# A change to a kernel

A Trainium2 kernel in Tile for eight cores. Each change is traced through the code before it is run; then its result is given, and at the end why.

## The inputs

From the reference program:

~~~python
kernel_name = 'mk_adaln_d1_jaxref_r4_33bfbf'
~~~

The reference program's inputs, by name, type and shape, before any split over the cores:

~~~text
L0_attn_x: bfloat16 [2, 2048, 512]
L0_attn_w_qkv: bfloat16 [1536, 512]
L0_attn_w_swiglu: bfloat16 [4096, 512]
L0_attn_w_out: bfloat16 [512, 2048]
L0_ffn_gate_w: bfloat16 [512, 8]
L0_ffn_w1: bfloat16 [8, 512, 256]
L0_ffn_b1: bfloat16 [8, 256]
L0_ffn_w2: bfloat16 [8, 256, 512]
L0_ffn_b2: bfloat16 [8, 512]
L0_ffn_shared_w1: bfloat16 [512, 512]
L0_ffn_shared_b1: bfloat16 [512]
L0_ffn_shared_w2: bfloat16 [512, 512]
L0_ffn_shared_b2: bfloat16 [512]
L0_c: bfloat16 [2, 512]
L0_wmod: bfloat16 [512, 3072]
~~~

## The kernel

This version passes the check below.

~~~python
import numpy as np
import concourse.bass as bass
import concourse.tile as tile
from concourse import mybir
from concourse.masks import make_identity
from concourse.libnrt import PhysicalAddress, get_dma_mask_from_physical, logical_to_physical_core_id
from contextlib import ExitStack
BF = mybir.dt.bfloat16
F32 = mybir.dt.float32
AF = mybir.ActivationFunctionType
OP = mybir.AluOpType
EPS = 1.1920929e-07
GROUPS = [list(range(8))]
ALL = ("core_a", "core_b", "hbm")
def input_shard_spec():
    return {
        "L0_attn_x": ("core_a", ("core_b", "hbm"), None),
        "L0_attn_w_swiglu": (ALL, None),
        "L0_attn_w_out": (None, ALL),
        "L0_wmod": (None, ALL),
    }
def kernel(tc, ins, outs):
    nc = tc.nc
    out = outs[0]
    x = ins["L0_attn_x"][:]
    c = ins["L0_c"][:]
    w_qkv = ins["L0_attn_w_qkv"][:]
    w_sw = ins["L0_attn_w_swiglu"][:]
    w_out = ins["L0_attn_w_out"][:]
    wmod = ins["L0_wmod"][:]
    gate_w = ins["L0_ffn_gate_w"][:]
    w1 = ins["L0_ffn_w1"][:]
    b1 = ins["L0_ffn_b1"][:]
    w2 = ins["L0_ffn_w2"][:]
    b2 = ins["L0_ffn_b2"][:]
    sw1 = ins["L0_ffn_shared_w1"][:]
    sb1 = ins["L0_ffn_shared_b1"][:]
    sw2 = ins["L0_ffn_shared_w2"][:]
    sb2 = ins["L0_ffn_shared_b2"][:]
    pid = nc.sync.partition_id()
    tab = np.zeros((8, 128, 9), np.float32)
    for p in range(8):
        tab[p, :, 8] = p // 4
        for r in range(8):
            if r // 4 == p // 4 and r < p:
                tab[p, :, r] = 1.0
    tab_d = nc.inline_tensor(tab, name="core_tab")
    gb_d = nc.dram_tensor("gate_rows", [8, 128], F32)
    gt_d = nc.dram_tensor("expert_gates", [2, 8, 256], BF)
    with ExitStack() as st:
        st.enter_context(tc.manual_schedule(engines={mybir.EngineType.PE, mybir.EngineType.Pool, mybir.EngineType.DVE, mybir.EngineType.Activation}))
        cp = st.enter_context(tc.tile_pool(name="const", bufs=1))
        wp = st.enter_context(tc.tile_pool(name="work", bufs=2))
        pp = st.enter_context(tc.tile_pool(name="psum", bufs=2, space=bass.MemoryType.PSUM))
        def mm_tile(shape=(128, 512), name="mm"):
            return pp.tile(list(shape), F32, name=name, tag="mm", bufs=6)
        def tp_tile(name="tp"):
            return pp.tile([128, 8, 128], BF, name=name, tag="tp", bufs=2)
        crow = cp.tile([2, 512], BF, name="crow")
        nc.scalar.dma_start(crow[:], c)
        qn_kv = cp.tile([128, 512], BF, name="qn_kv")
        qn_q = cp.tile([64, 512], BF, name="qn_q")
        wq_v = w_qkv.rearrange("(t r c) d -> t r c d", t=3, r=8)
        wm = cp.tile([128, 4, 384], BF, name="wm")
        nc.scalar.dma_start(wm[:], wmod.rearrange("(k p) n -> p k n", p=128))
        for t in (1, 2):
            nc.sync.dma_start(qn_kv[(t - 1) * 64:t * 64, :], wq_v[t, bass.ds(pid, 1), :, :].rearrange("o c d -> (o c) d"))
        xs = cp.tile([128, 4, 512], BF, name="xs")
        nc.scalar.dma_start(xs[:, 0, :], x[0, 0:128, :])
        ctab = cp.tile([128, 9], F32, name="ctab")
        nc.sync.dma_start(ctab[:], tab_d[bass.ds(pid, 1), :, :].rearrange("o a b -> (o a) b"))
        for t in range(1, 4):
            nc.sync.dma_start(xs[:, t, :], x[0, t * 128:(t + 1) * 128, :])
        nc.sync.dma_start(qn_q[:], wq_v[0, bass.ds(pid, 1), :, :].rearrange("o c d -> (o c) d"))
        sw_nat = cp.tile([128, 4, 512], BF, name="sw_nat", tag="S")
        wo_nat = cp.tile([128, 4, 256], BF, name="wo_nat")
        ident = cp.tile([128, 128], BF, name="ident")
        make_identity(nc, ident[:])
        ones = cp.tile([128, 128], BF, name="ones")
        nc.vector.memset(ones[:], 1.0)
        zeros = cp.tile([128, 512], BF, name="zeros")
        nc.vector.memset(zeros[:], 0.0)
        onef = cp.tile([128, 1], F32, name="onef")
        nc.vector.memset(onef[:], 1.0)
        mhalf = cp.tile([128, 1], F32, name="mhalf")
        nc.vector.memset(mhalf[:], -0.5)
        tri = cp.tile([128, 128], BF, name="tri")
        nc.gpsimd.affine_select(out=tri[:], in_=ones[:], compare_op=OP.is_ge, fill=0.0,
                                base=0, pattern=[[1, 128]], channel_multiplier=-1)
        identf = cp.tile([128, 128], F32, name="identf")
        warm = mm_tile(name="warm")
        def warm_pe(n):
            for _ in range(n):
                nc.tensor.matmul(warm[:], lhsT=zeros[:, 0:128], rhs=zeros[:], start=True, stop=True)
        def rsqrt(dst, src):
            nc.gpsimd.tensor_tensor(out=dst, in0=src, in1=mhalf[:].to_broadcast([128, src.shape[1]]), op=OP.pow)
        mymod = cp.tile([128, 6], F32, name="mymod")
        everym = cp.tile([128, 8, 6], F32, name="everym")
        my_k = cp.tile([128, 4, 64], BF, name="my_k")
        my_v = cp.tile([128, 4, 64], BF, name="my_v")
        my_q = cp.tile([128, 4, 64], BF, name="my_q")
        wkT = cp.tile([128, 8, 4, 64], BF, name="wkT", tag="K0")
        wvT = cp.tile([128, 8, 4, 64], BF, name="wvT", tag="K1")
        wqT = cp.tile([128, 8, 4, 64], BF, name="wqT", tag="K2")
        my_ws = [cp.tile([128, 4, 128], BF, name=f"my_ws{i}") for i in range(4)]
        wsT = [cp.tile([128, 8, 4, 128], BF, name=f"wsT{i}", tag=f"A{i}") for i in range(4)]
        my_wo = [cp.tile([128, 512], BF, name=f"my_wo{j}") for j in range(2)]
        woT = [cp.tile([128, 8, 512], BF, name=f"woT{j}") for j in range(2)]
        mine = cp.tile([128, 8], F32, name="mine")
        every = cp.tile([128, 8, 8], F32, name="every")
        def ln_stats(mv, src):
            bs = wp.tile([128, 6], F32, name="bs", bufs=4)
            nc.vector.bn_stats(out=bs[:], in_=src)
            nc.vector.bn_aggr(out=mv, in_=bs[:])
        def ln_apply(dst_bf, src, mv, rs):
            nc.vector.tensor_scalar(out=dst_bf, in0=src, scalar1=mv[:, 0:1], scalar2=rs, op0=OP.subtract, op1=OP.mult)
        def layernorm_tile(src, dst_bf):
            mv = wp.tile([128, 2], F32, name="mv", bufs=4)
            ln_stats(mv[:], src)
            rs = wp.tile([128, 1], F32, name="rs", bufs=4)
            nc.vector.tensor_scalar(out=rs[:], in0=mv[:, 1:2], scalar1=1e-5, scalar2=None, op0=OP.add)
            rsqrt(rs[:], rs[:])
            ln_apply(dst_bf, src, mv, rs[:])
        modc = cp.tile([128, 24], F32, name="modc")
        hT = cp.tile([128, 4, 512], BF, name="hT")
        def transpose_mod(xn, t, ln, dstT, eng):
            tp = tp_tile("tpx")
            for d in range(4):
                nc.tensor.transpose(tp[:, d, :], xn[:, d * 128:(d + 1) * 128], ident[:])
            sh, scl = 12 * ln, 12 * ln + 4
            for d in range(4):
                dst = dstT[:, d, t * 128:(t + 1) * 128]
                if eng == 0:
                    nc.vector.tensor_scalar(out=dst, in0=tp[:, d, :], scalar1=modc[:, scl + d:scl + d + 1],
                                            scalar2=modc[:, sh + d:sh + d + 1], op0=OP.mult, op1=OP.add)
                else:
                    nc.scalar.activation(dst, tp[:, d, :], AF.Identity,
                                         scale=modc[:, scl + d:scl + d + 1], bias=modc[:, sh + d:sh + d + 1])
        cs = ExitStack()
        cc = cs.enter_context(tc.collective(replica_groups=GROUPS, shared_outs=[everym[:], wkT[:], wvT[:], wqT[:], *[w[:] for w in wsT], *[w[:] for w in woT], every[:]], sems=11))
        sems = list(cc.sems)
        def send(dst, src, pat):
            s = sems.pop(0)
            inc = cc.remote_dma_broadcast_einops(dst, src, remote_sem=s, repeat=pat)
            cc.wait_inc(s, inc, acquire=[dst])
        cps = mm_tile((128, 8), "cps")
        warm_pe(2)
        for k in range(4):
            nc.tensor.matmul(cps[:, 2 * k:2 * k + 2], lhsT=crow[:, k * 128:(k + 1) * 128], rhs=ident[0:2, 0:2], start=True, stop=True)
        ce = cp.tile([128, 8], F32, name="ce")
        nc.scalar.activation(ce[:], cps[:], AF.Exp, scale=-1.0)
        nc.vector.tensor_scalar(out=ce[:], in0=ce[:], scalar1=1.0, scalar2=None, op0=OP.add)
        nc.vector.reciprocal(ce[:], ce[:])
        sc = cp.tile([128, 4, 2], BF, name="sc")
        nc.vector.tensor_tensor(out=sc[:].rearrange("p a b -> p (a b)"), in0=cps[:], in1=ce[:], op=OP.mult)
        mps = mm_tile((128, 3, 2), "mps")
        warm_pe(3)
        for i in range(3):
            for k in range(4):
                nc.tensor.matmul(mps[:, i, :], lhsT=wm[:, k, i * 128:(i + 1) * 128], rhs=sc[:, k, :], start=(k == 0), stop=(k == 3))
        nc.scalar.activation(mymod[:].rearrange("p (b i) -> p i b", i=3), mps[:], AF.Copy)
        send(everym[:], mymod[:], "R p f -> S p R f")
        warm_pe(1)
        mv1 = cp.tile([128, 4, 2], F32, name="mv1")
        rs1 = cp.tile([128, 4], F32, name="rs1")
        xns = []
        def ln1_stats(t0, t1):
            for t in range(t0, t1):
                ln_stats(mv1[:, t, :], xs[:, t, :])
            nc.vector.tensor_scalar(out=rs1[:, t0:t1], in0=mv1[:, t0:t1, 1], scalar1=1e-5, scalar2=None, op0=OP.add)
        def ln1_apply(t):
            xn = wp.tile([128, 512], BF, name="xn", bufs=4)
            ln_apply(xn[:], xs[:, t, :], mv1[:, t, :], rs1[:, t:t + 1])
            xns.append(xn)
        def send_w(dst, src):
            send(dst[:].rearrange("p r k c -> p r (k c)"), src[:].rearrange("p k c -> p (k c)"), "R p f -> S p R f")
        tp = tp_tile("tpk")
        for d in range(4):
            nc.tensor.transpose(tp[:, d, :], qn_kv[:, d * 128:(d + 1) * 128], ident[:])
        ln1_stats(0, 1)
        nc.vector.tensor_copy(my_k[:], tp[:, 0:4, 0:64])
        send_w(wkT, my_k)
        rsqrt(rs1[:, 0:1], rs1[:, 0:1])
        nc.vector.tensor_copy(my_v[:], tp[:, 0:4, 64:128])
        send_w(wvT, my_v)
        warm_pe(3)
        tp = tp_tile("tpq")
        for d in range(4):
            nc.tensor.transpose(tp[:, d, 0:64], qn_q[:, d * 128:(d + 1) * 128], ident[0:64, 0:64])
        nc.scalar.activation(my_q[:], tp[:, 0:4, 0:64], AF.Copy, scale=-1.0)
        warm_pe(1)
        ln1_stats(1, 2)
        ln1_apply(0)
        rsqrt(rs1[:, 1:2], rs1[:, 1:2])
        send_w(wqT, my_q)
        for dst in (sw_nat[0:1, 0, 0:1], wo_nat[0:1, 0, 0:1]):
            nc.gpsimd.memset(dst, 0.0)
        nc.sync.dma_start(sw_nat[:], w_sw.rearrange("(a p) d -> p a d", p=128))
        nc.sync.dma_start(wo_nat[:], w_out.rearrange("(a p) f -> p a f", p=128))
        mdif = cp.tile([128, 24], F32, name="mdif")
        mdv = mdif[:].rearrange("p (r i) -> p r i", i=3)
        nc.vector.tensor_tensor(out=mdv, in0=everym[:, :, 3:6], in1=everym[:, :, 0:3], op=OP.subtract)
        nc.vector.scalar_tensor_tensor(out=modc[:].rearrange("p (r i) -> p r i", i=3), in0=mdv, scalar=ctab[:, 8:9],
                                       in1=everym[:, :, 0:3], op0=OP.mult, op1=OP.add)
        mod2 = modc[:].rearrange("p (l a) -> p l a", l=2)
        nc.vector.tensor_scalar(out=mod2[:, :, 4:8], in0=mod2[:, :, 4:8], scalar1=1.0, scalar2=None, op0=OP.add)
        hsq = cp.tile([128, 4, 512], BF, name="hsq", tag="E")
        def h_sq(t):
            tok = slice(t * 128, (t + 1) * 128)
            nc.vector.tensor_tensor(out=hsq[:, :, tok], in0=hT[:, :, tok], in1=hT[:, :, tok], op=OP.mult)
        def ws_transpose(i):
            tp = tp_tile("tps")
            for d in range(4):
                nc.tensor.transpose(tp[:, d, :], sw_nat[:, i, d * 128:(d + 1) * 128], ident[:])
            nc.vector.tensor_copy(my_ws[i][:], tp[:, 0:4, :])
        ln1_apply(1)
        ln1_stats(2, 3)
        rsqrt(rs1[:, 2:3], rs1[:, 2:3])
        transpose_mod(xns[0], 0, 0, hT, 0)
        transpose_mod(xns[1], 1, 0, hT, 1)
        warm_pe(1)
        ln1_apply(2)
        h_sq(0)
        ln1_stats(3, 4)
        rsqrt(rs1[:, 3:4], rs1[:, 3:4])
        h_sq(1)
        epsq = cp.tile([128, 4], F32, name="epsq")
        kst = cp.tile([128, 4, 2], F32, name="kst")
        qst = cp.tile([128, 4], F32, name="qst")
        ssqs = cp.tile([128, 8], F32, name="ssqs")
        w_sb = cp.tile([128, 4, 512], BF, name="w_sb", tag="F")
        wv_sb = cp.tile([128, 4, 512], BF, name="wv_sb", tag="G")
        eq_sb = cp.tile([128, 4, 512], BF, name="eq_sb", tag="S")
        def proj(part, t):
            ps = mm_tile(name="qkv")
            for d in range(4):
                rhs = (wqT, wkT, wvT)[part][:, :, d, :]
                nc.tensor.matmul(ps[:].rearrange("p (a b) -> p a b", a=8), lhsT=hT[:, d, t * 128:(t + 1) * 128], rhs=rhs,
                                 start=(d == 0), stop=(d == 3))
            return ps
        def sum_sq(ps, idx):
            junk = wp.tile([128, 512], BF, name="junk", tag="bft", bufs=4)
            nc.scalar.activation(junk[:], ps[:], AF.Square, scale=512.0 ** -0.5, accum_out=ssqs[:, idx:idx + 1])
        kps = []
        msp = mm_tile((128, 4), "msp")
        def k_exp(t):
            nc.scalar.activation(w_sb[:, t, :], kps[t][:], AF.Exp, scale=kst[:, t, 1:2])
        def k_proj(t):
            kps.append(proj(1, t))
            for d in range(4):
                nc.tensor.matmul(msp[:, t:t + 1], lhsT=hsq[:, d, t * 128:(t + 1) * 128], rhs=ones[:, 0:1], start=(d == 0), stop=(d == 3))
            nc.vector.tensor_scalar(out=kst[:, t, 0:1], in0=msp[:, t:t + 1], scalar1=1.0 / 512, scalar2=EPS, op0=OP.mult, op1=OP.add)
            nc.vector.tensor_scalar(out=epsq[:, t:t + 1], in0=kst[:, t, 0:1], scalar1=EPS, scalar2=None, op0=OP.mult)
            sum_sq(kps[t], t)
            nc.vector.tensor_tensor(out=kst[:, t, 1:2], in0=ssqs[:, t:t + 1], in1=epsq[:, t:t + 1], op=OP.add)
            rsqrt(kst[:, t, :], kst[:, t, :])
        k_proj(0)
        transpose_mod(xns[2], 2, 0, hT, 0)
        ln1_apply(3)
        h_sq(2)
        k_proj(1)
        k_exp(0)
        transpose_mod(xns[3], 3, 0, hT, 0)
        h_sq(3)
        k_proj(2)
        ws_transpose(0)
        send_w(wsT[0], my_ws[0])
        k_exp(1)
        k_proj(3)
        ws_transpose(1)
        send_w(wsT[1], my_ws[1])
        k_exp(2)
        k_exp(3)
        tot = mm_tile((128, 2, 4, 4), "tot")
        def totals(i, src, t):
            for b in range(4):
                nc.tensor.matmul(tot[:, i, b, t:t + 1], lhsT=src[:, t, b * 128:(b + 1) * 128], rhs=ones[:, 0:1], start=True, stop=True)
        qps = []
        def q_proj(t):
            qps.append(proj(0, t))
        def q_norm(t):
            sum_sq(qps[t], 4 + t)
            nc.vector.tensor_scalar(out=qst[:, t:t + 1], in0=ssqs[:, 4 + t:5 + t], scalar1=epsq[:, t:t + 1], scalar2=1.0 if t < 2 else 4.0, op0=OP.add, op1=OP.mult)
            rsqrt(qst[:, t:t + 1], qst[:, t:t + 1])
        def q_stats(t):
            q_proj(t)
            q_norm(t)
        def q_sigmoid(t):
            th = wp.tile([128, 512], F32, name="th", tag="f32t", bufs=3)
            nc.scalar.activation(th[:], qps[t][:], AF.Tanh, scale=qst[:, t:t + 1])
            nc.gpsimd.tensor_scalar(out=eq_sb[:, t, :], in0=th[:], scalar1=-0.5, scalar2=0.5, op0=OP.mult, op1=OP.add)
        def q_exp(t):
            nc.scalar.activation(eq_sb[:, t, :], qps[t][:], AF.Exp, scale=qst[:, t:t + 1])
        gB = cp.tile([128, 2, 512], F32, name="gB")
        gcol = cp.tile([128, 2, 4], F32, name="gcol")
        gabs = cp.tile([128, 2, 4], F32, name="gabs")
        grow = cp.tile([8, 128], F32, name="grow")
        gsrc = mod2[:, :, 8:12]
        nc.vector.scalar_tensor_tensor(out=gabs[:], in0=gsrc, scalar=-1.0, in1=gsrc, op0=OP.mult, op1=OP.max)
        nc.vector.tensor_scalar(out=gabs[:], in0=gabs[:], scalar1=0.25, scalar2=2.0, op0=OP.max, op1=OP.mult)
        nc.vector.tensor_scalar(out=gcol[:], in0=gsrc, scalar1=0.0, scalar2=0.5, op0=OP.is_ge, op1=OP.subtract)
        nc.vector.tensor_tensor(out=gcol[:], in0=gcol[:], in1=gabs[:], op=OP.mult)
        nc.vector.tensor_copy(identf[:], ident[:])
        for t in range(4):
            ps = proj(2, t)
            nc.vector.scalar_tensor_tensor(out=wv_sb[:, t, :], in0=ps[:], scalar=kst[:, t, 0:1], in1=w_sb[:, t, :], op0=OP.mult, op1=OP.mult)
            if t < 2:
                ws_transpose(t + 2)
                if t == 0:
                    send_w(wsT[2], my_ws[2])
        gps = mm_tile((8, 128), "gps")
        nc.tensor.matmul(gps[:], lhsT=gcol[:].rearrange("p a b -> p (a b)"), rhs=identf[:], start=True, stop=True)
        nc.vector.tensor_copy(grow[:], gps[:])
        nc.sync.dma_start(gb_d[:, :], grow[:])
        nc.sync.dma_start(gB[:].rearrange("p l (a b) -> p (l a) b", a=4), gb_d[:, :].unsqueeze(0).to_broadcast([128, 8, 128]))
        for i, src in ((0, w_sb), (1, wv_sb)):
            for t in range(4):
                totals(i, src, t)
        nc.vector.tensor_reduce(out=mine[:], in_=tot[:].rearrange("p i b t -> p (i b) t"), axis=mybir.AxisListType.X, op=OP.add)
        send(every[:], mine[:], "R p f -> S p R f")
        q_stats(0)
        q_stats(1)
        q_exp(0)
        q_exp(1)
        send_w(wsT[3], my_ws[3])
        tots = cp.tile([128, 2, 4, 4], F32, name="tots")
        nc.vector.tensor_copy(tots[:], tot[:])
        pre = cp.tile([128, 4, 2, 4], F32, name="pre")
        nc.vector.memset(pre[:, 0], 0.0)
        nc.vector.memset(pre[:, 0, 0], 1e-6)
        for t in range(3):
            nc.vector.tensor_tensor(out=pre[:, t + 1], in0=pre[:, t], in1=tots[:, :, :, t], op=OP.add)
        def wo_transpose(j):
            tp = tp_tile("tpo")
            for d in range(4):
                nc.tensor.transpose(tp[:, d, :], wo_nat[:, d, j * 128:(j + 1) * 128], ident[:])
            nc.scalar.activation(my_wo[j][:].rearrange("p (a b) -> p a b", a=4), tp[:, 0:4, :], AF.Copy)
            send(woT[j][:], my_wo[j][:], "R p f -> S p R f")
        gw = cp.tile([128, 4, 8], BF, name="gw")
        nc.sync.dma_start(gw[:], gate_w.rearrange("(k p) e -> p k e", p=128))
        brow = cp.tile([20, 128], BF, name="brow")
        nc.sync.dma_start(brow[0:16, :], b1.rearrange("e (a b) -> (e a) b", a=2))
        nc.sync.dma_start(brow[16:20, :], sb1.rearrange("(a b) -> a b", a=4))
        b2s = cp.tile([128, 512], BF, name="b2s")
        nc.gpsimd.memset(b2s[:], 0.0)
        nc.sync.dma_start(b2s[0:8, :], b2)
        nc.sync.dma_start(b2s[8:9, :], sb2.rearrange("(o d) -> o d", o=1))
        sws = cp.tile([128, 2, 4, 512], BF, name="sws")
        w1s = cp.tile([128, 8, 4, 256], BF, name="w1s")
        w2s = cp.tile([128, 8, 2, 512], BF, name="w2s")
        def load_moe():
            for dst in (sws[0:1, 0, 0, 0:1], w1s[0:1, 0, 0, 0:1], w1s[0:1, 4, 0, 0:1], sws[0:1, 1, 0, 0:1], w2s[0:1, 0, 0, 0:1], w2s[0:1, 4, 0, 0:1]):
                nc.gpsimd.memset(dst, 0.0)
            nc.sync.dma_start(sws[:, 0, :, :], sw1.rearrange("(k p) h -> p k h", p=128))
            for e in range(0, 8, 4):
                nc.sync.dma_start(w1s[:, e:e + 4, :, :].rearrange("p e k h -> p (e k) h"), w1[e:e + 4].rearrange("e (k p) h -> p (e k) h", p=128))
            nc.sync.dma_start(sws[:, 1, :, :], sw2.rearrange("(k p) h -> p k h", p=128))
            for e in range(0, 8, 4):
                nc.sync.dma_start(w2s[:, e:e + 4, :, :].rearrange("p e k h -> p (e k) h"), w2[e:e + 4].rearrange("e (k p) h -> p (e k) h", p=128))
        yT = cp.tile([128, 4, 512], BF, name="yT", tag="E")
        crs = cp.tile([128, 8, 8], F32, name="crs")
        crb = cp.tile([128, 8], F32, name="crb")
        car = cp.tile([128, 4, 2, 4], F32, name="car")
        def carries():
            nc.vector.tensor_tensor(out=crs[:], in0=every[:], in1=ctab[:, 0:8].unsqueeze(2).to_broadcast([128, 8, 8]), op=OP.mult)
            nc.vector.tensor_reduce(out=crb[:], in_=crs[:].rearrange("p r f -> p f r"), axis=mybir.AxisListType.X, op=OP.add)
            nc.vector.tensor_tensor(out=car[:].rearrange("p t i b -> p t (i b)"), in0=pre[:].rearrange("p t i b -> p t (i b)"),
                                    in1=crb[:].unsqueeze(1).to_broadcast([128, 4, 8]), op=OP.add)
        def cum(src, t):
            ps = mm_tile((128, 4, 128), name="cum")
            for b in range(4):
                nc.tensor.matmul(ps[:, b, :], lhsT=src[:, t, b * 128:(b + 1) * 128], rhs=tri[:], start=True, stop=True)
            return ps
        dens = cp.tile([128, 4, 4, 128], F32, name="dens", tag="H")
        def eq_transpose(t):
            tp = tp_tile("tpe")
            for b in range(4):
                nc.tensor.transpose(tp[:, b, :], eq_sb[:, t, b * 128:(b + 1) * 128], ident[:])
            return tp
        def y_den(ps, t, b):
            nc.vector.scalar_tensor_tensor(out=dens[:, t, b, :], in0=ps[:, b, :], scalar=car[:, t, 0, b:b + 1], in1=dens[:, t, b, :], op0=OP.add, op1=OP.mult)
        def y_num(ps, t, b, out):
            nc.vector.scalar_tensor_tensor(out=out, in0=ps[:, b, :], scalar=car[:, t, 1, b:b + 1], in1=dens[:, t, b, :], op0=OP.add, op1=OP.mult)
        late = {}
        def y_piece(tb):
            t, b = tb
            if b == 0:
                cw, cv = cum(w_sb, t), cum(wv_sb, t)
                for bb in range(4):
                    nc.scalar.activation(dens[:, t, bb, :], cw[:, bb, :], AF.Identity, bias=car[:, t, 0, bb:bb + 1])
                late[t] = cv, eq_transpose(t)
            nc.vector.reciprocal(dens[:, t, b, :], dens[:, t, b, :])
            y_num(late[t][0], t, b, dens[:, t, b, :])
            if b == 3:
                nc.vector.tensor_tensor(out=yT[:, :, t * 128:(t + 1) * 128], in0=dens[:, t], in1=late[t][1][:, 0:4, :], op=OP.mult)
        act = cp.tile([128, 16, 512], BF, name="act", tag="B")
        def swiglu(t, hooks={}):
            tok = slice(t * 128, (t + 1) * 128)
            for i in range(4):
                gps = mm_tile((128, 4, 128), name="gps2")
                ups = mm_tile((128, 4, 128), name="ups")
                for g0, ps in ((4, gps), (0, ups)):
                    for r in range(4):
                        for k in range(4):
                            nc.tensor.matmul(ps[:, r, :], lhsT=wsT[i][:, g0 + r, k, :], rhs=yT[:, k, tok], start=(k == 0), stop=(k == 3))
                sg = wp.tile([128, 4, 128], BF, name="silu", tag="bft", bufs=4)
                nc.scalar.activation(sg[:], gps[:], AF.Silu)
                nc.vector.tensor_tensor(out=act[:, i:16:4, tok], in0=ups[:], in1=sg[:], op=OP.mult)
                for fn, a in hooks.get(i, ()):
                    fn(a)
        x2 = cp.tile([128, 4, 512], F32, name="x2", tag="H")
        h2T = cp.tile([128, 4, 512], BF, name="h2T", tag="F")
        gates = cp.tile([128, 4, 9], BF, name="gates")
        gT = cp.tile([128, 512], BF, name="gT")
        nc.gpsimd.memset(gT[:], 0.0)
        gbc = [cp.tile([128, 8, 256], BF, name=f"gbc{h}", tag=f"K{h}") for h in range(2)]
        nc.vector.memset(gates[:], 1.0)
        xn2 = [None] * 4
        def outproj(t):
            ps = mm_tile(name="ops")
            tok = slice(t * 128, (t + 1) * 128)
            for d in range(4):
                nc.tensor.matmul(ps[:, d * 128:(d + 1) * 128], lhsT=hT[:, d, tok], rhs=ident[:], start=(d == 0), stop=False)
            for f in range(16):
                nc.tensor.matmul(ps[:], lhsT=act[:, f, tok], rhs=woT[f % 2][:, f // 2, :], start=False, stop=(f == 15))
            nc.vector.tensor_tensor(out=x2[:, t, :], in0=ps[:], in1=gB[:, 0, :], op=OP.mult)
            nc.vector.tensor_tensor(out=x2[:, t, :], in0=x2[:, t, :], in1=xs[:, t, :], op=OP.add)
            xn = wp.tile([128, 512], BF, name="xn", bufs=4)
            layernorm_tile(x2[:, t, :], xn[:])
            xn2[t] = xn
        def h2_transpose(t):
            transpose_mod(xn2[t], t, 1, h2T, 1)
        def router(t):
            tok = slice(t * 128, (t + 1) * 128)
            lg = mm_tile((128, 8), "lg")
            for d in range(4):
                nc.tensor.matmul(lg[:], lhsT=h2T[:, d, tok], rhs=gw[:, d, :], start=(d == 0), stop=(d == 3))
            ls = wp.tile([128, 8], F32, name="ls")
            nc.vector.tensor_copy(ls[:], lg[:])
            m8 = wp.tile([128, 8], F32, name="m8")
            nc.vector.max(out=m8[:], in_=ls[:])
            dd = wp.tile([128, 2], F32, name="dd")
            nc.vector.tensor_scalar(out=dd[:, 0:1], in0=m8[:, 0:1], scalar1=m8[:, 1:2], scalar2=0.5, op0=OP.subtract, op1=OP.mult)
            nc.scalar.activation(dd[:, 0:1], dd[:, 0:1], AF.Tanh)
            nc.vector.tensor_scalar(out=dd[:, 1:2], in0=dd[:, 0:1], scalar1=-0.5, scalar2=0.5, op0=OP.mult, op1=OP.add)
            nc.vector.tensor_scalar(out=dd[:, 0:1], in0=dd[:, 0:1], scalar1=0.5, scalar2=0.5, op0=OP.mult, op1=OP.add)
            ga = wp.tile([128, 8], F32, name="gaa")
            nc.vector.tensor_scalar(out=ga[:], in0=ls[:], scalar1=m8[:, 0:1], scalar2=dd[:, 0:1], op0=OP.is_equal, op1=OP.mult)
            gb = wp.tile([128, 8], F32, name="gbb")
            nc.vector.tensor_scalar(out=gb[:], in0=ls[:], scalar1=m8[:, 1:2], scalar2=dd[:, 1:2], op0=OP.is_equal, op1=OP.mult)
            nc.vector.tensor_tensor(out=gates[:, t, 0:8], in0=ga[:], in1=gb[:], op=OP.add)
        def gate_transpose(t):
            tp = tp_tile("tpg")
            nc.tensor.transpose(tp[0:9, 0, :], gates[:, t, :], ident[:])
            nc.vector.tensor_copy(gT[0:9, t * 128:(t + 1) * 128], tp[0:9, 0, :])
            if t % 2:
                h = t // 2
                nc.sync.dma_start(gt_d[h], gT[0:8, h * 256:(h + 1) * 256])
                nc.sync.dma_start(gbc[h][:], gt_d[h].unsqueeze(0).to_broadcast([128, 8, 256]))
        early = []
        for t in range(2):
            early.append((cum(w_sb, t), cum(wv_sb, t)))
        for t in range(2):
            tp = eq_transpose(t)
            nc.scalar.activation(dens[:, t], tp[:, 0:4, :], AF.Identity, bias=onef[:])
        carries()
        q_proj(2)
        q_proj(3)
        for t in range(2):
            for b in range(4):
                y_den(early[t][0], t, b)
            nc.scalar.activation(dens[:, t], dens[:, t], AF.Abs_reciprocal_sqrt)
            nc.scalar.activation(dens[:, t], dens[:, t], AF.Square)
        for t in range(2):
            for b in range(4):
                y_num(early[t][1], t, b, yT[:, b, t * 128:(t + 1) * 128])
        q_norm(2)
        q_norm(3)
        q_sigmoid(2)
        q_sigmoid(3)
        bps = tp_tile("bps")
        nc.tensor.transpose(bps[:, 0, 0:20], brow[:], ident[0:20, 0:20])
        bcol = cp.tile([128, 20], F32, name="bcol")
        nc.vector.tensor_copy(bcol[:], bps[:, 0, 0:20])
        swiglu(0, {i: [(y_piece, (2, i))] + ([(wo_transpose, i - 1)] if i in (1, 2) else []) for i in range(4)})
        cs.close()
        load_moe()
        swiglu(1, {i: [(y_piece, (3, i))] for i in range(4)})
        outproj(0)
        swiglu(2, {2: [(h2_transpose, 0)]})
        router(0)
        outproj(1)
        swiglu(3, {0: [(gate_transpose, 0)], 2: [(h2_transpose, 1)]})
        router(1)
        outproj(2)
        hs = cp.tile([128, 20, 512], BF, name="hs", tag="B")
        def shared1(h):
            hh = slice(h * 256, (h + 1) * 256)
            for j0 in range(0, 4, 2):
                if h == 0 and j0 == 2:
                    gate_transpose(1)
                ps = mm_tile((128, 2, 256), name="m1")
                for j in range(2):
                    for k in range(4):
                        nc.tensor.matmul(ps[:, j, :], lhsT=sws[:, 0, k, (j0 + j) * 128:(j0 + j + 1) * 128], rhs=h2T[:, k, hh], start=(k == 0), stop=(k == 3))
                for j in range(2):
                    nc.scalar.activation(hs[:, 16 + j0 + j, hh], ps[:, j, :], AF.Gelu, bias=bcol[:, 16 + j0 + j:17 + j0 + j])
        def expert1(e, h):
            hh = slice(h * 256, (h + 1) * 256)
            ps = mm_tile((128, 2, 256), name="m1")
            for j in range(2):
                for k in range(4):
                    nc.tensor.matmul(ps[:, j, :], lhsT=w1s[:, e, k, j * 128:(j + 1) * 128], rhs=h2T[:, k, hh], start=(k == 0), stop=(k == 3))
            gl = wp.tile([128, 2, 256], BF, name="gl", bufs=6)
            for j in range(2):
                nc.scalar.activation(gl[:, j, :], ps[:, j, :], AF.Gelu, bias=bcol[:, e * 2 + j:e * 2 + j + 1])
            nc.vector.tensor_tensor(out=hs[:, e * 2:e * 2 + 2, hh], in0=gl[:], in1=gbc[h][:, e:e + 1, :].to_broadcast([128, 2, 256]), op=OP.mult)
        shared1(0)
        outproj(3)
        h2_transpose(2)
        for e in range(8):
            expert1(e, 0)
            if e == 2:
                router(2)
            if e == 3:
                h2_transpose(3)
            if e == 6:
                router(3)
            if e == 7:
                gate_transpose(2)
        shared1(1)
        gate_transpose(3)
        for e in range(8):
            expert1(e, 1)
        yo = cp.tile([128, 4, 512], BF, name="yo", tag="G")
        pieces = [(0, 0, 512), (1, 0, 512), (2, 0, 256), (2, 256, 512), (3, 0, 256), (3, 256, 512)]
        gat = [cp.tile([128, 7, c1 - c0], BF, name=f"gat{i}", tag=f"A{i}" if i < 4 else ("K2", "K1")[i - 4]) for i, (t, c0, c1) in enumerate(pieces)]
        ov = out[:, :, :].rearrange("b (r t p) d -> t p (b r) d", r=4, t=4)
        with tc.collective(replica_groups=GROUPS, shared_outs=[g[:] for g in gat], sems=len(pieces)) as cc:
            for t, c0, c1 in pieces:
                ps = mm_tile((128, c1 - c0), name="m2")
                tok = slice(t * 128, (t + 1) * 128)
                nc.tensor.matmul(ps[:], lhsT=gT[:, tok], rhs=b2s[:, c0:c1], start=True, stop=False)
                for j in range(4):
                    nc.tensor.matmul(ps[:], lhsT=hs[:, 16 + j, tok], rhs=sws[:, 1, j, c0:c1], start=False, stop=False)
                for e in range(8):
                    for j in range(2):
                        nc.tensor.matmul(ps[:], lhsT=hs[:, e * 2 + j, tok], rhs=w2s[:, e, j, c0:c1], start=False, stop=(e == 7 and j == 1))
                tm = wp.tile([128, c1 - c0], F32, name="tm", tag="f32t", bufs=3)
                nc.vector.tensor_tensor(out=tm[:], in0=ps[:], in1=gB[:, 1, c0:c1], op=OP.mult)
                nc.vector.tensor_tensor(out=yo[:, t, c0:c1], in0=tm[:], in1=x2[:, t, c0:c1], op=OP.add)
            for arm in tc.SwitchCoreId([mybir.EngineType.Pool, mybir.EngineType.SP]):
                base = arm.logical - arm.logical % 8
                phys = [logical_to_physical_core_id(base + r, arm.node_id_4) for r in range(8)]
                rank = arm.logical % 8
                me = int(arm) % 128
                if rank == 0:
                    cc.wait_entry_barrier(synchronizes=[g[:] for g in gat])
                    total = sum(bin(get_dma_mask_from_physical(p, me)).count("1") for p in phys[1:])
                    for i, (t, c0, c1) in enumerate(pieces):
                        nc.sync.dma_start(ov[t, :, 0, c0:c1], yo[:, t, c0:c1])
                        cc.wait_inc(cc.sems[i], total, acquire=[gat[i][:]])
                        nc.sync.dma_start(ov[t, :, 1:8, c0:c1], gat[i][:])
                else:
                    root = PhysicalAddress.from_phys(phys[0], node_id=arm.node_id_4)
                    mask = get_dma_mask_from_physical(me, phys[0])
                    for i, (t, c0, c1) in enumerate(pieces):
                        cc.remote_dma(gat[i][:, rank - 1, :], yo[:, t, c0:c1], remote_sem=cc.sems[i],
                                      pid=root.pnc, routing_id=root.rid, dma_engine_mask=mask)
~~~

## The check

Each version is built for the chip and then run in the instruction-level simulator with its race detector on. The run must end, and the outputs must be finite and agree with the reference within bounds. A version can fail by a data race, a semaphore race, a deadlock, NaN or inf, wrong values, a read of memory that it has not written, or a refusal by the build. The simulator fills memory that was never written with NaN and refuses most reads of bytes that still belong to an earlier tile. Tile gives a tile its slot at its first write; tiles of one tag take their slots in the order in which the code first writes them, while other ready work may be reordered; a deadlock over slots is found when the kernel is built. The race detector takes semaphore waits and drains, with what follows from them, as order. Queue order serves between TensorE's matmuls and transposes, except in the row-tile case below; on another engine it does not order a compute instruction's write after an earlier compute instruction's read, whatever the distance. It also counts as data races, when nothing orders them, two engines on one PSUM bank and 32-partition quadrant, reads included; two matmuls from different row tiles of one tiling mode into one bank and quadrant; and two Pool instructions in which different Q7 cores both read or both write the same 16 partitions, the cores being counted from each operand's start partition. A wait on an engine's compute instruction covers its earlier compute instructions. Most reads of SBUF or PSUM bytes last written under another tensor's name are refused, padding included.

## Change 1, to the kernel above

~~~diff
--- before.py
+++ after.py
@@ -48,7 +48,7 @@
     gb_d = nc.dram_tensor("gate_rows", [8, 128], F32)
     gt_d = nc.dram_tensor("expert_gates", [2, 8, 256], BF)
     with ExitStack() as st:
-        st.enter_context(tc.manual_schedule(engines={mybir.EngineType.PE, mybir.EngineType.Pool, mybir.EngineType.DVE, mybir.EngineType.Activation}))
+        st.enter_context(tc.manual_schedule(engines={mybir.EngineType.PE, mybir.EngineType.Pool, mybir.EngineType.DVE, mybir.EngineType.Activation, mybir.EngineType.SP}))
         cp = st.enter_context(tc.tile_pool(name="const", bufs=1))
         wp = st.enter_context(tc.tile_pool(name="work", bufs=2))
         pp = st.enter_context(tc.tile_pool(name="psum", bufs=2, space=bass.MemoryType.PSUM))
@@ -80,8 +80,6 @@
         nc.vector.memset(ones[:], 1.0)
         zeros = cp.tile([128, 512], BF, name="zeros")
         nc.vector.memset(zeros[:], 0.0)
-        onef = cp.tile([128, 1], F32, name="onef")
-        nc.vector.memset(onef[:], 1.0)
         mhalf = cp.tile([128, 1], F32, name="mhalf")
         nc.vector.memset(mhalf[:], -0.5)
         tri = cp.tile([128, 128], BF, name="tri")
@@ -214,16 +212,15 @@
                 nc.tensor.transpose(tp[:, d, :], sw_nat[:, i, d * 128:(d + 1) * 128], ident[:])
             nc.vector.tensor_copy(my_ws[i][:], tp[:, 0:4, :])
         ln1_apply(1)
-        ln1_stats(2, 3)
-        rsqrt(rs1[:, 2:3], rs1[:, 2:3])
         transpose_mod(xns[0], 0, 0, hT, 0)
         transpose_mod(xns[1], 1, 0, hT, 1)
         warm_pe(1)
-        ln1_apply(2)
         h_sq(0)
+        ln1_stats(2, 3)
+        rsqrt(rs1[:, 2:3], rs1[:, 2:3])
         ln1_stats(3, 4)
         rsqrt(rs1[:, 3:4], rs1[:, 3:4])
-        h_sq(1)
+        ln1_apply(2)
         epsq = cp.tile([128, 4], F32, name="epsq")
         kst = cp.tile([128, 4, 2], F32, name="kst")
         qst = cp.tile([128, 4], F32, name="qst")
@@ -245,8 +242,9 @@
         msp = mm_tile((128, 4), "msp")
         def k_exp(t):
             nc.scalar.activation(w_sb[:, t, :], kps[t][:], AF.Exp, scale=kst[:, t, 1:2])
-        def k_proj(t):
+        def k_mm(t):
             kps.append(proj(1, t))
+        def k_st(t):
             for d in range(4):
                 nc.tensor.matmul(msp[:, t:t + 1], lhsT=hsq[:, d, t * 128:(t + 1) * 128], rhs=ones[:, 0:1], start=(d == 0), stop=(d == 3))
             nc.vector.tensor_scalar(out=kst[:, t, 0:1], in0=msp[:, t:t + 1], scalar1=1.0 / 512, scalar2=EPS, op0=OP.mult, op1=OP.add)
@@ -254,21 +252,26 @@
             sum_sq(kps[t], t)
             nc.vector.tensor_tensor(out=kst[:, t, 1:2], in0=ssqs[:, t:t + 1], in1=epsq[:, t:t + 1], op=OP.add)
             rsqrt(kst[:, t, :], kst[:, t, :])
-        k_proj(0)
+        k_mm(0)
+        h_sq(1)
         transpose_mod(xns[2], 2, 0, hT, 0)
+        k_mm(1)
         ln1_apply(3)
+        k_st(0)
         h_sq(2)
-        k_proj(1)
+        transpose_mod(xns[3], 3, 0, hT, 0)
+        k_mm(2)
+        k_st(1)
         k_exp(0)
-        transpose_mod(xns[3], 3, 0, hT, 0)
         h_sq(3)
-        k_proj(2)
         ws_transpose(0)
         send_w(wsT[0], my_ws[0])
+        k_mm(3)
+        k_st(2)
         k_exp(1)
-        k_proj(3)
         ws_transpose(1)
         send_w(wsT[1], my_ws[1])
+        k_st(3)
         k_exp(2)
         k_exp(3)
         tot = mm_tile((128, 2, 4, 4), "tot")
@@ -280,7 +283,7 @@
             qps.append(proj(0, t))
         def q_norm(t):
             sum_sq(qps[t], 4 + t)
-            nc.vector.tensor_scalar(out=qst[:, t:t + 1], in0=ssqs[:, 4 + t:5 + t], scalar1=epsq[:, t:t + 1], scalar2=1.0 if t < 2 else 4.0, op0=OP.add, op1=OP.mult)
+            nc.vector.tensor_scalar(out=qst[:, t:t + 1], in0=ssqs[:, 4 + t:5 + t], scalar1=epsq[:, t:t + 1], scalar2=4.0 if t else 1.0, op0=OP.add, op1=OP.mult)
             rsqrt(qst[:, t:t + 1], qst[:, t:t + 1])
         def q_stats(t):
             q_proj(t)
@@ -308,6 +311,7 @@
                 ws_transpose(t + 2)
                 if t == 0:
                     send_w(wsT[2], my_ws[2])
+        q_proj(0)
         gps = mm_tile((8, 128), "gps")
         nc.tensor.matmul(gps[:], lhsT=gcol[:].rearrange("p a b -> p (a b)"), rhs=identf[:], start=True, stop=True)
         nc.vector.tensor_copy(grow[:], gps[:])
@@ -318,11 +322,10 @@
                 totals(i, src, t)
         nc.vector.tensor_reduce(out=mine[:], in_=tot[:].rearrange("p i b t -> p (i b) t"), axis=mybir.AxisListType.X, op=OP.add)
         send(every[:], mine[:], "R p f -> S p R f")
-        q_stats(0)
-        q_stats(1)
+        q_norm(0)
+        send_w(wsT[3], my_ws[3])
         q_exp(0)
-        q_exp(1)
-        send_w(wsT[3], my_ws[3])
+        q_proj(1)
         tots = cp.tile([128, 2, 4, 4], F32, name="tots")
         nc.vector.tensor_copy(tots[:], tot[:])
         pre = cp.tile([128, 4, 2, 4], F32, name="pre")
@@ -371,28 +374,31 @@
             for b in range(4):
                 nc.tensor.matmul(ps[:, b, :], lhsT=src[:, t, b * 128:(b + 1) * 128], rhs=tri[:], start=True, stop=True)
             return ps
-        dens = cp.tile([128, 4, 4, 128], F32, name="dens", tag="H")
+        dens = [None] * 4
+        def new_den(t):
+            dens[t] = wp.tile([128, 4, 128], F32, name="dens", bufs=2)
         def eq_transpose(t):
             tp = tp_tile("tpe")
             for b in range(4):
                 nc.tensor.transpose(tp[:, b, :], eq_sb[:, t, b * 128:(b + 1) * 128], ident[:])
             return tp
         def y_den(ps, t, b):
-            nc.vector.scalar_tensor_tensor(out=dens[:, t, b, :], in0=ps[:, b, :], scalar=car[:, t, 0, b:b + 1], in1=dens[:, t, b, :], op0=OP.add, op1=OP.mult)
+            nc.vector.scalar_tensor_tensor(out=dens[t][:, b, :], in0=ps[:, b, :], scalar=car[:, t, 0, b:b + 1], in1=dens[t][:, b, :], op0=OP.add, op1=OP.mult)
         def y_num(ps, t, b, out):
-            nc.vector.scalar_tensor_tensor(out=out, in0=ps[:, b, :], scalar=car[:, t, 1, b:b + 1], in1=dens[:, t, b, :], op0=OP.add, op1=OP.mult)
+            nc.vector.scalar_tensor_tensor(out=out, in0=ps[:, b, :], scalar=car[:, t, 1, b:b + 1], in1=dens[t][:, b, :], op0=OP.add, op1=OP.mult)
         late = {}
         def y_piece(tb):
             t, b = tb
             if b == 0:
                 cw, cv = cum(w_sb, t), cum(wv_sb, t)
+                new_den(t)
+                late[t] = cv, eq_transpose(t)
                 for bb in range(4):
-                    nc.scalar.activation(dens[:, t, bb, :], cw[:, bb, :], AF.Identity, bias=car[:, t, 0, bb:bb + 1])
-                late[t] = cv, eq_transpose(t)
-            nc.vector.reciprocal(dens[:, t, b, :], dens[:, t, b, :])
-            y_num(late[t][0], t, b, dens[:, t, b, :])
+                    nc.scalar.activation(dens[t][:, bb, :], cw[:, bb, :], AF.Identity, bias=car[:, t, 0, bb:bb + 1])
+            nc.vector.reciprocal(dens[t][:, b, :], dens[t][:, b, :])
+            y_num(late[t][0], t, b, dens[t][:, b, :])
             if b == 3:
-                nc.vector.tensor_tensor(out=yT[:, :, t * 128:(t + 1) * 128], in0=dens[:, t], in1=late[t][1][:, 0:4, :], op=OP.mult)
+                nc.vector.tensor_tensor(out=yT[:, :, t * 128:(t + 1) * 128], in0=dens[t][:], in1=late[t][1][:, 0:4, :], op=OP.mult)
         act = cp.tile([128, 16, 512], BF, name="act", tag="B")
         def swiglu(t, hooks={}):
             tok = slice(t * 128, (t + 1) * 128)
@@ -457,37 +463,35 @@
                 h = t // 2
                 nc.sync.dma_start(gt_d[h], gT[0:8, h * 256:(h + 1) * 256])
                 nc.sync.dma_start(gbc[h][:], gt_d[h].unsqueeze(0).to_broadcast([128, 8, 256]))
-        early = []
-        for t in range(2):
-            early.append((cum(w_sb, t), cum(wv_sb, t)))
-        for t in range(2):
-            tp = eq_transpose(t)
-            nc.scalar.activation(dens[:, t], tp[:, 0:4, :], AF.Identity, bias=onef[:])
-        carries()
+        cw, cv = cum(w_sb, 0), cum(wv_sb, 0)
+        new_den(0)
+        tp = eq_transpose(0)
+        nc.vector.tensor_scalar(out=dens[0][:], in0=tp[:, 0:4, :], scalar1=1.0, scalar2=None, op0=OP.add)
+        q_norm(1)
         q_proj(2)
         q_proj(3)
-        for t in range(2):
-            for b in range(4):
-                y_den(early[t][0], t, b)
-            nc.scalar.activation(dens[:, t], dens[:, t], AF.Abs_reciprocal_sqrt)
-            nc.scalar.activation(dens[:, t], dens[:, t], AF.Square)
-        for t in range(2):
-            for b in range(4):
-                y_num(early[t][1], t, b, yT[:, b, t * 128:(t + 1) * 128])
-        q_norm(2)
-        q_norm(3)
-        q_sigmoid(2)
-        q_sigmoid(3)
+        carries()
+        for b in range(4):
+            y_den(cw, 0, b)
+        nc.scalar.activation(dens[0][:], dens[0][:], AF.Abs_reciprocal_sqrt)
+        nc.scalar.activation(dens[0][:], dens[0][:], AF.Square)
+        for b in range(4):
+            y_num(cv, 0, b, yT[:, b, 0:128])
+        def q_late(t):
+            if t > 1:
+                q_norm(t)
+            q_sigmoid(t)
         bps = tp_tile("bps")
         nc.tensor.transpose(bps[:, 0, 0:20], brow[:], ident[0:20, 0:20])
         bcol = cp.tile([128, 20], F32, name="bcol")
         nc.vector.tensor_copy(bcol[:], bps[:, 0, 0:20])
-        swiglu(0, {i: [(y_piece, (2, i))] + ([(wo_transpose, i - 1)] if i in (1, 2) else []) for i in range(4)})
+        yp = lambda t, *bs: [(y_piece, (t, b)) for b in bs]
+        swiglu(0, {0: [(q_late, 1), (q_late, 2)], 1: [*yp(1, 0, 1), (wo_transpose, 0)], 2: [*yp(1, 2, 3), (wo_transpose, 1)], 3: [(q_late, 3)]})
         cs.close()
         load_moe()
-        swiglu(1, {i: [(y_piece, (3, i))] for i in range(4)})
+        swiglu(1, {i: yp(2, i) for i in range(4)})
         outproj(0)
-        swiglu(2, {2: [(h2_transpose, 0)]})
+        swiglu(2, {0: yp(3, 0), 1: yp(3, 1), 2: [(h2_transpose, 0), *yp(3, 2)], 3: yp(3, 3)})
         router(0)
         outproj(1)
         swiglu(3, {0: [(gate_transpose, 0)], 2: [(h2_transpose, 1)]})
~~~

### Trace

1. Hunks in diff order.
- `manual_schedule` also takes SP, so `nc.sync` DMAs keep code order.
- `onef` and its memset go.
- LN1: `ln1_stats(2, 3)`, its `rsqrt` and `ln1_apply(2)` move later; `h_sq(1)` leaves this block.
- `k_proj` splits into `k_mm` (kps tiles, tag mm) and `k_st` (msp, kst, epsq, ssqs); the calls interleave anew.
- `q_norm` scale: 4.0 for t≥1, formerly for t≥2.
- `q_proj(0)` moves before `gps`; `q_exp(1)` goes; `q_proj(1)` follows `q_exp(0)`.
- `dens` becomes four work-pool tiles, bufs=2, leaving tag H to x2.
- `y_piece` transposes eq before the ACT writes of dens.
- The early pair of tiles becomes tile 0 only; `q_late` and `y_piece` become hooks spread over swiglu(0), (1) and (2).

2. SP in code order. Can SP block something its own wait needs? SP's list: the qn_kv, ctab, xs and qn_q loads, sw_nat, wo_nat, `gb_d` write, gB read, gw, brow, b2s, the `load_moe` loads, the gate DMAs, the output. The `gb_d` write waits for `grow`, which needs gps, gcol, identf; none of those needs a later SP load. sw_nat feeds `ws_transpose(0)`, later in the code. brow is loaded before `bps`. With every engine in code order, data edges all point backward in the code, so only slots can close a cycle. The engine on which `cc.wait_inc` waits is not printed; each send precedes its own wait in the code and all eight cores run the same sequence, so no forward edge appears there either.

3. Removed `onef`. Its sole reader was `bias=onef[:]`, removed with the early loop. The replacement is an immediate `scalar1=1.0` on DVE, reading bf16 PSUM `tp[:, 0:4, :]` and writing fp32 SBUF: one PSUM input, legal. The Trainium skill's PSUM page allows VectorE reads of any dtype there.

4. LN1 order. `ln1_apply` runs 0, 1, 2, 3, so `xns` indices match. `ln1_apply(2)` follows `rsqrt(rs1[:, 2:3])`; `ln1_apply(3)` follows the rsqrt of column 3; `transpose_mod(xns[2])` and `(xns[3])` follow their applies. xn has bufs=4, so no reuse before outproj.

5. K pipeline. Sequence: k_mm(0), h_sq(1), mod 2, k_mm(1), k_st(0), h_sq(2), mod 3, k_mm(2), k_st(1), k_exp(0), h_sq(3), k_mm(3), k_st(2), k_exp(1), k_st(3), k_exp(2), k_exp(3).
 - Inputs: k_st(0) reads hsq 0, written before; k_st(1) reads hsq 1, written after k_mm(0); k_st(2) reads hsq 2; k_st(3) reads hsq 3. k_mm(2) reads hT tile 2 and k_mm(3) tile 3, both written.
 - Slots: live mm tiles are kps0, kps1, msp, kps2 = 4 at k_mm(2); k_exp(0) frees kps0, and kps1, 2, 3, msp = 4 follow. Warm's last write precedes k_mm(0). Six slots suffice.
 - msp columns share a bank, and each start clears its bits. Each group of four matmuls closes before the next opens, so no partial sum is lost.

6. Q numbers. my_q is negated by `scale=-1.0`. With 4.0, qst becomes half the norm, so th = tanh(-q/2) and 0.5 - 0.5·th is sigmoid(q). Tile 1 now takes `q_sigmoid(1)` and no `q_exp(1)`, and `y_piece` multiplies by the transposed sigmoid. Tile 0 keeps factor 1.0, exp(-q), and (1+e)·den inverted by rsqrt then square. Scale and consumer agree for every t.

7. eq_sb shares tag S with sw_nat. Its first write is `q_exp(0)`; sw_nat's last read is `ws_transpose(3)` in the V loop, earlier. Tile 1's rows come from Pool in the hook after swiglu(0) i=0, and `eq_transpose(1)` comes after i=1.

8. mm slots around the new order. After the V loop: qps0, gps, tot = 3. `q_exp(0)` frees qps0; q_proj(1) makes qps1; the tots copy frees tot. Then cw, cv, qps2, qps3 join qps1: 5. y_den and y_num free cw and cv. swiglu(0) i=0: qps1, 2, 3, gps2, ups = 5. Hook 0 frees qps1 and qps2. i=1: qps3 + 2, then cw, cv: 3. i=2: qps3, cv, two more = 4; `yp(1, 2, 3)` frees cv. `q_late(3)` at i=3 frees qps3. swiglu(1) and (2) hold one cv plus two. The maximum is 5 of 6.
 - Would fixed rotation catch qps3, after which six more tiles are first written before its release? Slots come from a free pool, so a long-lived tile does not pin a rotation.

9. tp, two slots. eq_transpose(0) is consumed by the tensor_scalar; bps by the bcol copy. At hook 1 the late[1] tile is held while wo_transpose(0) takes the other. `yp(1, 2, 3)` ends with b=3, releasing late[1] before wo_transpose(1). In swiglu(2), late[3] is held while h2_transpose(0) takes the second; gate_transpose(0) falls in swiglu(3), after release. Peak 2, enough.

10. y order and yT. swiglu(1) reads yT tile 1, completed at hook i=2 of swiglu(0); swiglu(2) reads tile 2, completed in swiglu(1) i=3; swiglu(3) reads tile 3, completed in swiglu(2) i=3. `carries()` precedes every use of car and follows the every send and pre.
 - dens, bufs=2: tile 2's first write follows y_num of tile 0, and tile 3's follows piece (1, 3). Each of the four `bb` slices is written before its reciprocal.

11. Tag F: h2T replaces w_sb. Does h2_transpose(0) write before w_sb's last read? cum(w_sb, 3) is in `yp(3, 0)`, hook i=0 of swiglu(2); h2_transpose(0) is at i=2. The ACT write waits for PE work that is earlier. Tag G (yo) comes far later. Tag B: ACT's hs write in shared1(0) waits for outproj(3)'s PE reads of act; PE needs two m1 slots, a tp slot for `gate_transpose(1)` and one ops slot to get there, and no SP DMA stands in front of those matmuls, so no cycle.

12. Space, since dens adds 4096 bytes. Const pool per partition: through wm, xs, ctab, S, wo_nat and the small constants to my_q 20544; K tags 12288, my_ws 4096, wsT 32768, my_wo 2048, woT 16384 give 88128; through gB 109344; through b2s 111520; sws, w1s, w2s 40960 give 152480; car group, H 8192, B 20480 and the rest reach 182784. Work pool: bs, mv, rs 384; xn 4096; bft 4096; f32t 6144; router 320; gl 6144; dens 4096: 25280. Total 208064. The SBUF page of the Trainium skill leaves about 208 KiB, so about 4,800 spare. Any hidden allocation is not printed.

13. Sends: everym, k, v, q, ws0, ws1, ws2, every, ws3, wo0, wo1 = 11, equal to `sems=11`, and both wo sends precede `cs.close()`. q_late items pass an int and y_piece items a tuple; both match their functions.

14. Forecast: no step yields a fault. The riskiest new access is h2T over w_sb's bytes, closed by `0: yp(3, 0)` standing before `2: [(h2_transpose, 0)`; the second risk is the space margin of about 4,800 bytes. SP's fixed order adds no forward edge. A pass is expected.

Verdict before the run: it passes the check (chance of passing: 84 in 100).

### Result

The version passed the check.

## Why change 1 passed

A near version deadlocked:

~~~text
concourse.bass_interp.DeadlockException: Deadlock detected!
Tile x2_524 (needed by I-997, InstTensorTensor from kernel.py::431) is waiting for a slot of tag 'H' of pool 'const' (bufs=1); all of that tag's slots are held by dens_522.
If the tiles on a line above must be live at the same time, raise bufs= for their tag or give some of them another tag.
Core 0, ins I-998, InstTensorTensor from kernel.py::432 deadlocked waiting for instruction I-997, InstTensorTensor from kernel.py::431 to complete in instruction I-998
Core 0, ins I-1002, InstBNStats from kernel.py::113 deadlocked waiting for instruction I-998, InstTensorTensor from kernel.py::432 to complete in instruction I-1002
[cut]
~~~

From that version to this one (the hunks that bear on the fault; 3 others are left out):

~~~diff
--- before.py
+++ after.py
@@ -377,5 +375,7 @@
                 nc.tensor.matmul(ps[:, b, :], lhsT=src[:, t, b * 128:(b + 1) * 128], rhs=tri[:], start=True, stop=True)
             return ps
-        dens = cp.tile([128, 4, 4, 128], F32, name="dens", tag="H")
+        dens = [None] * 4
+        def new_den(t):
+            dens[t] = wp.tile([128, 4, 128], F32, name="dens", bufs=2)
         def eq_transpose(t):
             tp = tp_tile("tpe")
@@ -392,11 +392,12 @@
             if b == 0:
                 cw, cv = cum(w_sb, t), cum(wv_sb, t)
+                new_den(t)
                 late[t] = cv, eq_transpose(t)
                 for bb in range(4):
-                    nc.scalar.activation(dens[:, t, bb, :], cw[:, bb, :], AF.Identity, bias=car[:, t, 0, bb:bb + 1])
-            nc.vector.reciprocal(dens[:, t, b, :], dens[:, t, b, :])
-            y_num(late[t][0], t, b, dens[:, t, b, :])
+                    nc.scalar.activation(dens[t][:, bb, :], cw[:, bb, :], AF.Identity, bias=car[:, t, 0, bb:bb + 1])
+            nc.vector.reciprocal(dens[t][:, b, :], dens[t][:, b, :])
+            y_num(late[t][0], t, b, dens[t][:, b, :])
             if b == 3:
-                nc.vector.tensor_tensor(out=yT[:, :, t * 128:(t + 1) * 128], in0=dens[:, t], in1=late[t][1][:, 0:4, :], op=OP.mult)
+                nc.vector.tensor_tensor(out=yT[:, :, t * 128:(t + 1) * 128], in0=dens[t][:], in1=late[t][1][:, 0:4, :], op=OP.mult)
         act = cp.tile([128, 16, 512], BF, name="act", tag="B")
         def swiglu(t, hooks={}):
@@ -464,6 +465,7 @@
                 nc.sync.dma_start(gbc[h][:], gt_d[h].unsqueeze(0).to_broadcast([128, 8, 256]))
         cw, cv = cum(w_sb, 0), cum(wv_sb, 0)
+        new_den(0)
         tp = eq_transpose(0)
-        nc.vector.tensor_scalar(out=dens[:, 0], in0=tp[:, 0:4, :], scalar1=1.0, scalar2=None, op0=OP.add)
+        nc.vector.tensor_scalar(out=dens[0][:], in0=tp[:, 0:4, :], scalar1=1.0, scalar2=None, op0=OP.add)
         q_norm(1)
         q_proj(2)
~~~

The likeliest place to break is tag H, a `bufs=1` tag of the const pool. The change moves `y_piece` for t=3 from `swiglu(1)` into `swiglu(2, {0: yp(3, 0), ...})`, after `outproj(0)`, whose first `x2` write needs tag H.

The near version keeps `dens = cp.tile([128, 4, 4, 128], F32, name="dens", tag="H")`. DVE is in `manual_schedule`, so it keeps code order. I-997, the first x2 multiply, waits for `dens_522` to leave H. The reciprocals, `y_num` and the last `yT` multiply of tile 3, which are the remaining DVE uses of dens, stand behind it. The message says the same: x2_524 waits for tag 'H', "all of that tag's slots are held by dens_522".

This version gives each tile `wp.tile([128, 4, 128], F32, name="dens", bufs=2)`, so x2 is alone in H. Two slots suffice: tile 2 is first written in `swiglu(1)`, after tile 0's last `y_num`; tile 3 in `swiglu(2)`, after tile 1's last read in `swiglu(0)`.

In the kernel before the change the shared tag was safe because `y_piece` for t=3 ended in `swiglu(1)`, ahead of `outproj(0)`. The deciding rule, one slot held until its tile's last access, comes from the message and the stated slot rule.

On a chip. No chip run of this version is shown, and a pass in the simulator leaves that open.

The trace in hindsight. The forecast was right. Step 10 comes closest, with the two-slot rotation of dens. Step 1 noted "leaving tag H to x2", but no step set dens's last reads against `outproj(0)`'s first x2 write, and step 14 ranked h2T over w_sb as riskiest instead; the dens split was weighed only for space and rotation.

Step 11 is false at "no SP DMA stands in front of those matmuls": the m1 matmuls ahead of `outproj(3)` on PE read `sws`, loaded through `nc.sync.dma_start`. That load is earlier and does not depend on act, so the conclusion stands.

Step 8 miscounts "six more tiles": between qps3's first write and its release at `q_late(3)`, ten mm tiles are first written, eight in the four rounds of `swiglu(0)` and the `cw`, `cv` of tile 1. Its answer, slots from a free pool, does not depend on the count.

Step 12's sum recounts to 208064, with about 4,800 spare; its doubt over hidden allocations is settled by the build. Step 2 left the wait engine open: here `cc.wait_inc` declares a count and itself holds no engine. Its "all eight cores run the same sequence" is false for the last collective, where rank 0 only waits and the other ranks only send; the change leaves that code alone.

To carry over. When a change moves a tile's last uses later on an engine kept in code order, compare them with the first write of the next tile on its `bufs=1` tag; if that write comes first on the same engine, the build deadlocks.
